# Layer-normed gated cross-attention followed by a gated sign-weight linear layer

A Trainium2 kernel in raw Bass, and a series of changes to it. Each change is traced through the code, then its result is given.

The kernel handles the 32 batch elements as 16 pairs of 128 partitions, and each engine runs its own software-pipelined program: a peeled start, a two-step hardware loop and a peeled tail. The tensor engine makes keys, values, scores, transposes and the feed-forward product in eight PSUM banks; the scalar engine does exponentials, normalisation and copies; the vector engine does maxima, statistics, residuals and results; Pool makes the norm factors, divides the probabilities and normalises `x1`. The normalised `x1` is transposed and split into float16 parts `turned_hi` and `turned_lo`, which are multiplied by the float16 signs. `ctx_in`, `keys_values`, `up`, `x1`, `probs` and `probs_t` have two slots chosen by pair parity, while `turned_hi`, `turned_lo`, `ps_turned`, `ps_attn` and `ps_ffn` have one. Counting semaphores, one increment per pair or per half pair for most of them, order every producer, reader and overwriter.

## The reference

~~~python
import numpy as np
import jax
import jax.numpy as jnp
def _softmax(x, axis=-1):
    return jax.nn.softmax(x, axis=axis)
def _gelu(x):
    return jax.nn.gelu(x, approximate=True)
def _silu(x):
    return jax.nn.silu(x)
def _sigmoid(x):
    return jax.nn.sigmoid(x)
def _layernorm(x, axis=-1, eps=1e-05):
    m = jnp.mean(x, axis=axis, keepdims=True)
    v = jnp.var(x, axis=axis, keepdims=True)
    return (x - m) / jnp.sqrt(v + eps)
def _scatter_add(tgt, idx, src, axis=0):
    return tgt.at[idx].add(src)
def _segment_sum(src, seg, n):
    return jax.ops.segment_sum(src, seg, n)
kernel_name = 'mk_flamingo_gated_d1_seqx_r8_8cf8cb'
def setup_inputs(seed: int=0):
    np.random.seed(seed)
    _w = jnp.asarray
    def _rec_inputs():
        import jax
        import jax.numpy as jnp
        _rk = jax.random.key(seed)
        x = -0.0003929 + 0.9999 * jax.random.normal(jax.random.fold_in(_rk, 1), (32, 64, 512), jnp.float32)
        _lenS = 64 - jax.random.randint(jax.random.fold_in(_rk, 7), (32,), 0, max(1, 64 // 4) + 1, jnp.int32)
        _lenS2 = 64 - jax.random.randint(jax.random.fold_in(_rk, 8), (32,), 0, max(1, 64 // 4) + 1, jnp.int32)
        _ctx_1024P = jax.random.normal(jax.random.fold_in(_rk, 11), (32, 16, 128), jnp.float32)
        _ctx_1024c = jax.random.dirichlet(jax.random.fold_in(_rk, 511), 0.3 * jnp.ones((16,), jnp.float32), (32, 64))
        _ctx_1024t = jnp.einsum('bsk,bkd->bsd', _ctx_1024c, _ctx_1024P)
        _ctx_1024t = _ctx_1024t * jax.lax.rsqrt(jnp.mean(jnp.square(_ctx_1024t)) + 1e-12) * 0.953939
        ctx_1024 = -1.39393e-06 + 0.999914 * (_ctx_1024t + 0.3 * jax.random.normal(jax.random.fold_in(_rk, 611), (32, 64, 128), jnp.float32))
        _g = jax.random.normal(jax.random.fold_in(_rk, 9001), (2, 1), jnp.float32)
        _g = jnp.sign(_g) * jnp.maximum(jnp.abs(_g), 1.0) + (_g == 0) * 1.0
        g_xattn = _g[0]
        g_ffn = _g[1]
        return (x, ctx_1024, g_xattn, g_ffn)
    x, ctx_1024, g_xattn, g_ffn = _rec_inputs()
    def _L0_xattn_setup():
        import jax, jax.numpy as jnp
        import numpy as np
        import math
        DIM_V = 64
        key = jax.random.key(seed)
        k1, k2, k3, k4, k5, k6 = jax.random.split(key, 6)
        B, C, N, M = (8, DIM_V, 512, 128)
        pcd_up = jax.random.normal(k1, (B, C, N), dtype=jnp.float32)
        pcd_down = jax.random.normal(k2, (B, C, M), dtype=jnp.float32)
        s = 1.0 / math.sqrt(C)
        Wq = jax.random.normal(k3, (C, C), dtype=jnp.float32) * s
        Wk = jax.random.normal(k4, (C, C), dtype=jnp.float32) * s
        Wv = jax.random.normal(k5, (C, C), dtype=jnp.float32) * s
        Wskip = jax.random.normal(k6, (C, C), dtype=jnp.float32) * s
        return {'pcd_up': pcd_up, 'pcd_down': pcd_down, 'Wq': Wq, 'Wk': Wk, 'Wv': Wv, 'Wskip': Wskip}
    _L0_xattn_all = _L0_xattn_setup()
    _L0_xattn_in = {k: v for k, v in _L0_xattn_all.items() if k in ('Wq', 'Wk', 'Wv', 'Wskip')}
    del _L0_xattn_all
    def _L0_ffn_setup():
        import jax, jax.numpy as jnp
        import numpy as np
        import math
        IN_DIM = 512
        FEATURES = 512
        BATCH, SEQ = (8, 256)
        key = jax.random.key(seed)
        kx, kk = jax.random.split(key)
        x = jax.random.normal(kx, (BATCH, SEQ, IN_DIM), dtype=jnp.float32)
        kernel = jax.random.randint(kk, (IN_DIM, FEATURES), 0, 2) > 0
        scale = jnp.asarray(1.0 / math.sqrt(IN_DIM), dtype=jnp.float32)
        return {'x': x, 'kernel': kernel, 'scale': scale}
    _L0_ffn_all = _L0_ffn_setup()
    _L0_ffn_in = {k: v for k, v in _L0_ffn_all.items() if k in ('kernel', 'scale')}
    del _L0_ffn_all
    return {'x': x, 'ctx_1024': ctx_1024, 'g_xattn': g_xattn, 'g_ffn': g_ffn, 'L0_xattn_Wq': _L0_xattn_in['Wq'], 'L0_xattn_Wk': _L0_xattn_in['Wk'], 'L0_xattn_Wv': _L0_xattn_in['Wv'], 'L0_xattn_Wskip': _L0_xattn_in['Wskip'], 'L0_ffn_kernel': _L0_ffn_in['kernel'], 'L0_ffn_scale': _L0_ffn_in['scale']}
def reference(x, ctx_1024, g_xattn, g_ffn, L0_xattn_Wq, L0_xattn_Wk, L0_xattn_Wv, L0_xattn_Wskip, L0_ffn_kernel, L0_ffn_scale):
    import jax
    import jax.numpy as jnp
    def _L0_xattn_ref(pcd_up, pcd_down, Wq, Wk, Wv, Wskip):
        import jax, jax.numpy as jnp
        import numpy as np
        import math
        DIM_V = 64
        q = jnp.einsum('oc,bcn->bon', Wq, pcd_up)
        k = jnp.einsum('oc,bcm->bom', Wk, pcd_down)
        v = jnp.einsum('oc,bcm->bom', Wv, pcd_down)
        C = q.shape[1]
        scale = jnp.sqrt(jnp.asarray(C, dtype=q.dtype))
        energy = jnp.einsum('bcn,bcm->bnm', q, k) / scale
        attention = jax.nn.softmax(energy, axis=-1)
        x = jnp.einsum('bnm,bcm->bcn', attention, v)
        skip = jnp.einsum('oc,bcn->bon', Wskip, pcd_up)
        return skip + x
    def _L0_ffn_ref(x, kernel, scale):
        import jax, jax.numpy as jnp
        import numpy as np
        import math
        IN_DIM = 512
        FEATURES = 512
        BATCH, SEQ = (8, 256)
        w = kernel.astype(x.dtype) * 2.0 - 1.0
        return scale * jnp.einsum('bsi,if->bsf', x, w)
    x = x + jnp.tanh(g_xattn[0]) * _L0_xattn_ref(_layernorm(x, axis=-1), ctx_1024, L0_xattn_Wq, L0_xattn_Wk, L0_xattn_Wv, L0_xattn_Wskip)
    x = x + jnp.tanh(g_ffn[0]) * _L0_ffn_ref(_layernorm(x, axis=-1), L0_ffn_kernel, L0_ffn_scale)
    return x
_drawn_inputs = setup_inputs
def setup_inputs(seed=0):
    import zlib
    import numpy as np
    out = dict(_drawn_inputs(seed))
    spreads = {}
    factors = {}
    for name, (base, spread) in spreads.items():
        noise = np.random.default_rng([zlib.crc32(name.encode()), seed]).standard_normal(out[name].shape)
        drawn = base * np.exp(spread * noise) if base else spread * noise
        out[name] = jnp.asarray(drawn.astype(out[name].dtype))
    for name, factor in factors.items():
        out[name] = (out[name] * factor).astype(out[name].dtype)
    return out
~~~

## The kernel

This version passes the check below.

~~~python
from contextlib import ExitStack
import concourse.bass as bass
from concourse import mybir
F32 = mybir.dt.float32
F16 = mybir.dt.float16
U8 = mybir.dt.uint8
ALU = mybir.AluOpType
ACT = mybir.ActivationFunctionType
AX_X = mybir.AxisListType.X
P = 128
EPS = 1e-5
def live(count):
    return not isinstance(count, int) or count > 0
def flamingo_gated_block(nc, x, ctx, g_xattn, g_ffn, Wq, Wk, Wv, Wskip, signs, scale, out):
    B, C, N = x.shape
    M = ctx.shape[2]
    PAIRS = B * C // P
    NT = N // P
    WARM_UP = 7
    assert 2 * C == P and M == P and N == 4 * P and PAIRS % 2 == 0 and PAIRS >= 8
    x_pairs = x.rearrange("(t b) c n -> (b c) t n", b=2)
    ctx_pairs = ctx.rearrange("(t b) c m -> (b c) t m", b=2)
    out_pairs = out.rearrange("(t b) c n -> (b c) t n", b=2)
    halves = [slice(0, C), slice(C, 2 * C)]
    with ExitStack() as stack:
        def sbuf(name, shape, dtype=F32):
            return stack.enter_context(nc.sbuf_tensor(name, shape, dtype))
        def bank(name, shape):
            return stack.enter_context(nc.psum_tensor(name, shape, F32))
        def sem(name):
            return stack.enter_context(nc.semaphore(name))
        ident = sbuf("ident", [P, P])
        minus_half = sbuf("minus_half", [P, 2])
        wq_sb = sbuf("wq_sb", [C, C])
        wk_sb = sbuf("wk_sb", [C, C])
        wskip_twice = sbuf("wskip_twice", [C, 2, C])
        wv_twice = sbuf("wv_twice", [C, 2, C])
        gates = sbuf("gates", [P, 4])
        tanh_gates = sbuf("tanh_gates", [P, 2])
        ffn_gain = sbuf("ffn_gain", [P, 1])
        signs_raw = sbuf("signs_raw", [P, NT, N], U8)
        signs_sb = sbuf("signs_sb", [P, NT, N], F16)
        score_w = sbuf("score_w", [P, P])
        skip_w = sbuf("skip_w", [P, P])
        value_w = sbuf("value_w", [P, P])
        x_all = sbuf("x_all", [P, PAIRS, N])
        ctx_in = sbuf("ctx_in", [P, 2, M])
        keys_values = sbuf("keys_values", [P, 2, 2, P])
        up = sbuf("up", [P, 2, N])
        x1 = sbuf("x1", [P, 2, N])
        minus_max = sbuf("minus_max", [P, 2, NT])
        sums = sbuf("sums", [P, 2, NT])
        inv_sums = sbuf("inv_sums", [P, 2, NT])
        probs = sbuf("probs", [P, 2, 2, NT, M])
        probs_t = sbuf("probs_t", [P, 2, 2, N])
        moments = sbuf("moments", [P, 2, 6])
        mean_var = sbuf("mean_var", [P, 2, 2])
        var_eps = sbuf("var_eps", [P, 2])
        minus_mean = sbuf("minus_mean", [P, 2])
        rstd = sbuf("rstd", [P, 2])
        shift = sbuf("shift", [P, 2])
        x1_normed = sbuf("x1_normed", [P, NT, P])
        turned_hi = sbuf("turned_hi", [P, NT, P], F16)
        turned_lo = sbuf("turned_lo", [P, NT, P], F16)
        ps_scores = [bank(f"ps_scores{b}", [P, NT, M]) for b in range(2)]
        ps_probs_t = [bank(f"ps_probs_t{b}", [P, N]) for b in range(2)]
        ps_attn = bank("ps_attn", [P, N])
        ps_turned = bank("ps_turned", [P, NT, P])
        ps_ffn = bank("ps_ffn", [P, N])
        ps_kv = bank("ps_kv", [P, 4, P])
        setup_banks = [b[:, 0, :] for b in (ps_scores[0], ps_turned)] + [ps_probs_t[1][:, 0:C]]
        score_w_loaded = sem("score_w_loaded")
        w_loaded = sem("w_loaded")
        gates_loaded = sem("gates_loaded")
        signs_loaded = sem("signs_loaded")
        x_loaded = [sem(f"x_loaded{k}") for k in range(2)]
        ctx_loaded = [sem(f"ctx_loaded{k}") for k in range(2)]
        stored = sem("stored")
        consts_set = sem("consts_set")
        ident_ready = sem("ident_ready")
        tanh_ready = sem("tanh_ready")
        gain_ready = sem("gain_ready")
        w_products = sem("w_products")
        w_ready = sem("w_ready")
        first_keys_made = sem("first_keys_made")
        first_keys_ready = sem("first_keys_ready")
        signs_ready = sem("signs_ready")
        kv_made = sem("kv_made")
        attn_made = sem("attn_made")
        ffn_made = sem("ffn_made")
        x1_turned = sem("x1_turned")
        kv_ready = sem("kv_ready")
        up_ready = sem("up_ready")
        hi_ready = sem("hi_ready")
        probs_t0_ready = sem("probs_t0_ready")
        probs_t1_ready = sem("probs_t1_ready")
        lo_ready = sem("lo_ready")
        x_measured = sem("x_measured")
        x1_ready = sem("x1_ready")
        x1_measured = sem("x1_measured")
        out_ready = sem("out_ready")
        x1_normed_ready = sem("x1_normed_ready")
        scores_made = sem("scores_made")
        max_ready = sem("max_ready")
        exp_ready = sem("exp_ready")
        inv_ready = sem("inv_ready")
        probs_ready = sem("probs_ready")
        probs_turned = sem("probs_turned")
        aggregated = sem("aggregated")
        stats_ready = sem("stats_ready")
        rstd_made = sem("rstd_made")
        norm_ready = sem("norm_ready")
        moments_seen = sem("moments_seen")
        norm_seen = sem("norm_seen")
        block = stack.enter_context(nc.Block())
        def norms_in(t):
            if isinstance(t, int):
                return slice(0 if t + 2 < PAIRS else 1, 2 if t >= 1 else 1)
            return slice(0, 2)
        @block.sync
        def _(sp):
            def load_x(t, par):
                if live(t - 1):
                    sp.wait_ge(x_measured, t - 1)
                sp.dma_start(x_all[:, t, :], x_pairs[:, t, :]).then_inc(x_loaded[par], 16)
            def load_ctx(t, par):
                if live(t - 1):
                    sp.wait_ge(kv_made, t - 1)
                sp.dma_start(ctx_in[:, par, :], ctx_pairs[:, t, :]).then_inc(ctx_loaded[par], 16)
            def load(t, par):
                load_x(t, par)
                load_ctx(t, par)
            def store(t):
                sp.wait_ge(out_ready, t + 1)
                sp.dma_start(out_pairs[:, t, :], x_all[:, t, :]).then_inc(stored, 16)
            load_x(0, 0)
            sp.dma_start(wk_sb[:, :], Wk).then_inc(score_w_loaded, 16)
            sp.dma_start(wq_sb[:, :], Wq).then_inc(score_w_loaded, 16)
            load_ctx(0, 0)
            load_x(1, 1)
            twice = [C, 2, C]
            sp.dma_start(wv_twice[:, :, :], Wv[:, None, :].broadcast_to(twice)).then_inc(w_loaded, 16)
            sp.dma_start(wskip_twice[:, :, :], Wskip[:, None, :].broadcast_to(twice)).then_inc(w_loaded, 16)
            load_ctx(1, 1)
            sp.dma_start(signs_raw[:, :, :], signs.rearrange("(k p) f -> p k f", p=P)).then_inc(signs_loaded, 16)
            LAG = 7
            for t in range(2, LAG):
                load(t, t % 2)
            with sp.Fori(LAG, PAIRS - 2, 2) as t:
                for odd in range(2):
                    load(t + odd, (LAG + odd) % 2)
                    store(t + odd - LAG)
            for t in range(PAIRS - 1, PAIRS):
                load(t, t % 2)
            for t in range(PAIRS - 1 - LAG, PAIRS):
                store(t)
            sp.wait_ge(stored, 16 * PAIRS)
        @block.tensor
        def _(pe):
            def kv(t, par):
                pe.wait_ge(ctx_loaded[par], 16 * (t // 2 + 1) if isinstance(t, int) else (t - par) * 8 + 16)
                if live(t):
                    pe.wait_ge(kv_ready, t)
                pe.matmul(ps_kv[:, 0, :], score_w[:, :], ctx_in[:, par, :], start=True, stop=True)
                pe.matmul(ps_kv[:, 1, :], ctx_in[:, par, :], value_w[:, :], start=True, stop=True).then_inc(kv_made, 1)
            def first_keys():
                pe.wait_ge(ctx_loaded[0], 16)
                pe.wait_ge(w_ready, 1)
                pe.matmul(ps_kv[:, 0, :], score_w[:, :], ctx_in[:, 0, :], start=True, stop=True).then_inc(first_keys_made, 1)
            def first_values():
                pe.wait_ge(w_ready, 3)
                pe.matmul(ps_kv[:, 1, :], ctx_in[:, 0, :], value_w[:, :], start=True, stop=True).then_inc(kv_made, 1)
            def keep_warm(count):
                for _ in range(count):
                    pe.matmul(ps_ffn[:, 0:P], ident[:, :], ident[:, :], start=True, stop=True)
            def scores(t, b, par):
                if b == 0:
                    pe.wait_ge(up_ready, t + 1)
                    if live(t):
                        pe.wait_ge(kv_ready, t + 1)
                    else:
                        pe.wait_ge(first_keys_ready, 1)
                if live(2 * t + b - 1):
                    pe.wait_ge(exp_ready, 2 * t + b - 1)
                half = halves[b]
                for j in range(NT):
                    mm = pe.matmul(ps_scores[b][:, j, :], up[half, par, j * P:(j + 1) * P],
                                   keys_values[half, par, 0, :], start=True, stop=True)
                mm.then_inc(scores_made, 1)
            def values(t, par):
                pe.wait_ge(probs_t0_ready, t + 1)
                pe.wait_ge(probs_t1_ready, t + 1)
                for b, half in enumerate(halves):
                    mm = pe.matmul(ps_attn[half, :], keys_values[:, par, 1, half], probs_t[:, par, b, :],
                                   start=False, stop=True, skip_group_check=True)
                mm.then_inc(attn_made, 1)
            def ffn(t):
                pe.wait_ge(hi_ready, t + 1)
                pe.wait_ge(lo_ready, t + 1)
                if live(t):
                    pe.wait_ge(out_ready, t)
                for part in (turned_hi, turned_lo):
                    for k in range(NT):
                        mm = pe.matmul(ps_ffn[:, :], part[:, k, :], signs_sb[:, k, :],
                                       start=part is turned_hi and k == 0, stop=part is turned_lo and k == NT - 1)
                mm.then_inc(ffn_made, 1)
            def skip(t, par):
                if live(t):
                    pe.wait_ge(x1_ready, t)
                pe.matmul(ps_attn[:, :], skip_w[:, :], up[:, par, :], start=True, stop=False, skip_group_check=True)
            def turn_probs(t, b, par):
                pe.wait_ge(probs_ready, 2 * t + b + 1)
                for j in range(NT):
                    mm = pe.transpose(ps_probs_t[b][:, j * P:(j + 1) * P], probs[:, par, b, j, :], ident[:, :])
                mm.then_inc(probs_turned, 1)
            def turn_x1(t):
                pe.wait_ge(x1_normed_ready, t + 1)
                for k in range(NT):
                    mm = pe.transpose(ps_turned[:, k, :], x1_normed[:, k, :], ident[:, :])
                mm.then_inc(x1_turned, 1)
            def step(t, par, peeled=True):
                now = not peeled or 0 <= t < PAIRS
                before = not peeled or 1 <= t <= PAIRS
                if now:
                    scores(t, 0, par)
                if before:
                    turn_probs(t - 1, 1, 1 - par)
                if now:
                    scores(t, 1, par)
                if not peeled or t >= 3:
                    ffn(t - 3)
                if before:
                    values(t - 1, 1 - par)
                if not peeled or 2 <= t <= PAIRS + 1:
                    turn_x1(t - 2)
                if not peeled or t + 1 < PAIRS:
                    kv(t + 1, 1 - par)
                if now:
                    turn_probs(t, 0, par)
                    skip(t, par)
            pe.wait_ge(ident_ready, 2)
            keep_warm(WARM_UP)
            pe.wait_ge(score_w_loaded, 32)
            for b, half in enumerate(halves):
                mm = pe.matmul(setup_banks[0][half, half], wk_sb[:, :], wq_sb[:, :], start=True, stop=True)
            mm.then_inc(w_products, 1)
            keep_warm(2)
            first_keys()
            scores(0, 0, 0)
            pe.wait_ge(w_loaded, 32)
            for k, w in ((1, wv_twice), (2, wskip_twice)):
                pe.transpose(setup_banks[k][:, 0:C], w[:, :, :].rearrange("o b c -> o (b c)"),
                             ident[0:C, 0:C]).then_inc(w_products, 1)
            scores(0, 1, 0)
            first_values()
            skip(0, 0)
            kv(1, 1)
            keep_warm(4)
            scores(1, 0, 1)
            turn_probs(0, 0, 0)
            scores(1, 1, 1)
            turn_probs(0, 1, 0)
            kv(2, 0)
            values(0, 0)
            turn_probs(1, 0, 1)
            skip(1, 1)
            step(2, 0)
            pe.wait_ge(signs_ready, 1)
            for t in range(3, 5):
                step(t, t % 2)
            with pe.Fori(5, PAIRS - 2, 2) as t:
                for odd in range(2):
                    step(t + odd, (1 + odd) % 2, peeled=False)
            for t in range(PAIRS - 1, PAIRS + 3):
                step(t, t % 2)
        @block.scalar
        def _(act):
            def head(t):
                act.wait_ge(x1_turned, t + 1)
                if live(t):
                    act.wait_ge(ffn_made, t)
                nc.scalar.activation(turned_hi[:, :, :], ps_turned[:, :, :], ACT.Copy).then_inc(hi_ready, 1)
            def exponentials(t, b, par):
                act.wait_ge(max_ready, 2 * t + b + 1)
                for j in range(NT):
                    last = nc.scalar.activation(probs[:, par, b, j, :], ps_scores[b][:, j, :], ACT.Exp,
                                                bias=minus_max[:, b, j:j + 1], accum_out=sums[:, b, j:j + 1])
                last.then_inc(exp_ready, 1)
            def copy_kv(t, par):
                act.wait_ge(kv_made, t + 1)
                if live(t - 1):
                    act.wait_ge(attn_made, t - 1)
                nc.scalar.activation(keys_values[:, par, :, :], ps_kv[:, 0:2, :], ACT.Copy).then_inc(kv_ready, 1)
            def normalize(t, par):
                act.wait_ge(norm_ready, t + 1)
                nc.scalar.activation(up[:, par, :], x_all[:, t, :], ACT.Identity, bias=shift[:, 0:1],
                                     scale=rstd[:, 0:1]).then_inc(up_ready, 1)
            def copy_probs(t, par):
                act.wait_ge(probs_turned, 2 * t + 1)
                if live(t - 1):
                    act.wait_ge(attn_made, t - 1)
                nc.scalar.activation(probs_t[:, par, 0, :], ps_probs_t[0][:, :], ACT.Copy).then_inc(probs_t0_ready, 1)
            def step(t, par, peeled=True):
                now = not peeled or 0 <= t < PAIRS
                if now:
                    exponentials(t, 0, par)
                    exponentials(t, 1, par)
                if not peeled or t + 1 < PAIRS:
                    normalize(t + 1, 1 - par)
                    copy_kv(t + 1, 1 - par)
                if not peeled or 2 <= t <= PAIRS + 1:
                    head(t - 2)
                if now:
                    copy_probs(t, par)
            normalize(0, 0)
            act.wait_ge(first_keys_made, 1)
            nc.scalar.activation(keys_values[:, 0, 0, :], ps_kv[:, 0, :], ACT.Copy).then_inc(first_keys_ready, 1)
            act.wait_ge(gates_loaded, 48)
            nc.scalar.activation(tanh_gates[:, :], gates[:, 0:2], ACT.Tanh).then_inc(tanh_ready, 1)
            normalize(1, 1)
            exponentials(0, 0, 0)
            act.wait_ge(kv_made, 1)
            nc.scalar.activation(keys_values[:, 0, 1, :], ps_kv[:, 1, :], ACT.Copy).then_inc(kv_ready, 1)
            copy_kv(1, 1)
            exponentials(0, 1, 0)
            normalize(2, 0)
            copy_probs(0, 0)
            exponentials(1, 0, 1)
            exponentials(1, 1, 1)
            copy_kv(2, 0)
            copy_probs(1, 1)
            step(2, 0)
            with act.Fori(3, PAIRS - 2, 2) as t:
                for odd in range(2):
                    step(t + odd, (1 + odd) % 2, peeled=False)
            for t in range(PAIRS - 1, PAIRS + 2):
                step(t, t % 2)
        @block.vector
        def _(dve):
            def rest(t):
                dve.wait_ge(hi_ready, t + 1)
                nc.vector.tensor_tensor(turned_lo[:, :, :], ps_turned[:, :, :], turned_hi[:, :, :],
                                        ALU.subtract).then_inc(lo_ready, 1)
            def maxima(t, b):
                dve.wait_ge(scores_made, 2 * t + b + 1)
                nc.vector.tensor_reduce(minus_max[:, b, :], ps_scores[b][:, :, :], AX_X, ALU.max,
                                        negate=True).then_inc(max_ready, 1)
            def measure_x(t, par):
                dve.wait_ge(x_loaded[par], 16 * (t // 2 + 1) if isinstance(t, int) else (t - par) * 8 + 16)
                nc.vector.bn_stats(moments[:, 0, :], x_all[:, t, :]).then_inc(x_measured, 1)
            def residual(t, par):
                if live(t - 1):
                    dve.wait_ge(out_ready, t - 1)
                dve.wait_ge(attn_made, t + 1)
                nc.vector.tensor_tensor(x1[:, par, :], ps_attn[:, :], x_all[:, t, :], ALU.add).then_inc(x1_ready, 1)
            def measure_x1(t, par):
                dve.wait_ge(x1_ready, t + 1)
                nc.vector.bn_stats(moments[:, 1, :], x1[:, par, :]).then_inc(x1_measured, 1)
            def statistics(t):
                cols = norms_in(t)
                if cols.start == 0:
                    dve.wait_ge(x_measured, t + 3)
                if cols.stop == 2:
                    dve.wait_ge(x1_measured, t)
                if live(t + 2):
                    dve.wait_ge(norm_ready, t + 2)
                dve.sem_inc(moments_seen, 1)
                if cols.start == 0:
                    last = nc.vector.bn_aggr(mean_var[:, 0, :], moments[:, 0, :])
                if cols.stop == 2:
                    last = nc.vector.bn_aggr(mean_var[:, 1, :], moments[:, 1, :])
                last.then_inc(aggregated, 1)
                dve.wait_ge(aggregated, t + 3)
                nc.vector.tensor_scalar(minus_mean[:, cols], mean_var[:, cols, 0], -1.0, None, ALU.mult)
                nc.vector.tensor_scalar(var_eps[:, cols], mean_var[:, cols, 1], EPS, None,
                                        ALU.add).then_inc(stats_ready, 1)
            def invert(t, b):
                if live(2 * t + b - 1):
                    dve.wait_ge(probs_ready, 2 * t + b - 1)
                dve.wait_ge(exp_ready, 2 * t + b + 1)
                nc.vector.reciprocal(inv_sums[:, b, :], sums[:, b, :]).then_inc(inv_ready, 1)
            def result(t, par):
                dve.wait_ge(ffn_made, t + 1)
                nc.vector.scalar_tensor_tensor(out=x_all[:, t, :], in0=ps_ffn[:, :], scalar=ffn_gain[:, 0:1],
                                               in1=x1[:, par, :], op0=ALU.mult, op1=ALU.add).then_inc(out_ready, 1)
            def copy_probs(t, par):
                dve.wait_ge(probs_turned, 2 * t + 2)
                if live(t - 1):
                    dve.wait_ge(attn_made, t - 1)
                nc.vector.tensor_copy(probs_t[:, par, 1, :], ps_probs_t[1][:, :]).then_inc(probs_t1_ready, 1)
            def step(t, par, peeled=True):
                now = not peeled or 0 <= t < PAIRS
                before = not peeled or 1 <= t <= PAIRS
                if now:
                    maxima(t, 0)
                if before:
                    copy_probs(t - 1, 1 - par)
                if now:
                    maxima(t, 1)
                    invert(t, 0)
                if not peeled or t + 2 < PAIRS:
                    measure_x(t + 2, par)
                if not peeled or t >= 3:
                    result(t - 3, 1 - par)
                if before:
                    residual(t - 1, 1 - par)
                if now:
                    invert(t, 1)
                if before:
                    measure_x1(t - 1, 1 - par)
                if not peeled or 2 <= t <= PAIRS + 1:
                    rest(t - 2)
                if not peeled or t <= PAIRS:
                    statistics(t)
            def block_diagonal(w, k):
                dve.wait_ge(w_products, k + 1)
                for half in halves:
                    last = nc.vector.tensor_scalar(w[half, half], setup_banks[k][half, half if k == 0 else slice(0, C)],
                                                   tanh_gates[half, 0:1] if k else float(C) ** -0.5, None, ALU.mult)
                last.then_inc(w_ready, 1)
            nc.vector.memset(minus_half[:, :], -0.5).then_inc(consts_set, 1)
            for w in (score_w, skip_w, value_w):
                nc.vector.memset(w[:, :], 0.0).then_inc(consts_set, 1)
            step(-2, 0)
            dve.wait_ge(consts_set, 4)
            block_diagonal(score_w, 0)
            step(-1, 1)
            dve.wait_ge(tanh_ready, 1)
            nc.vector.tensor_tensor(ffn_gain[:, :], tanh_gates[:, 1:2], gates[:, 2:3], ALU.mult).then_inc(gain_ready, 1)
            maxima(0, 0)
            block_diagonal(value_w, 1)
            block_diagonal(skip_w, 2)
            dve.wait_ge(gain_ready, 1)
            maxima(0, 1)
            measure_x(2, 0)
            statistics(0)
            invert(0, 0)
            invert(0, 1)
            maxima(1, 0)
            maxima(1, 1)
            copy_probs(0, 0)
            invert(1, 0)
            measure_x(3, 1)
            residual(0, 0)
            invert(1, 1)
            measure_x1(0, 0)
            statistics(1)
            step(2, 0)
            with dve.Fori(3, PAIRS - 4, 2) as t:
                for odd in range(2):
                    step(t + odd, (1 + odd) % 2, peeled=False)
            for t in range(PAIRS - 3, PAIRS + 3):
                step(t, t % 2)
        @block.gpsimd
        def _(pool):
            def norm_factors(t):
                cols = norms_in(t)
                pool.wait_ge(stats_ready, t + 3)
                if live(t + 2) and (not isinstance(t, int) or t + 1 < PAIRS):
                    pool.wait_ge(up_ready, t + 2)
                nc.gpsimd.tensor_tensor(rstd[:, cols], var_eps[:, cols], minus_half[:, cols],
                                        ALU.pow).then_inc(rstd_made, 1)
                pool.wait_ge(rstd_made, t + 3)
                nc.gpsimd.tensor_tensor(shift[:, cols], minus_mean[:, cols], rstd[:, cols],
                                        ALU.mult).then_inc(norm_ready, 1)
            def normalize_x1(t, par):
                pool.wait_ge(norm_ready, t + 4)
                if live(t):
                    pool.wait_ge(x1_turned, t)
                pool.sem_inc(norm_seen, 1)
                nc.gpsimd.tensor_scalar(x1_normed[:, :, :].rearrange("p k n -> p (k n)"), x1[:, par, :],
                                        rstd[:, 1:2], shift[:, 1:2], ALU.mult, ALU.add).then_inc(x1_normed_ready, 1)
            def divide(t, b, par):
                pool.wait_ge(inv_ready, 2 * t + b + 1)
                nc.gpsimd.tensor_tensor(probs[:, par, b, :, :], probs[:, par, b, :, :],
                                        inv_sums[:, b, :, None].broadcast_to([P, NT, M]),
                                        ALU.mult).then_inc(probs_ready, 1)
            def step(t, par, peeled=True):
                if not peeled or 0 <= t < PAIRS:
                    divide(t, 0, par)
                    divide(t, 1, par)
                if not peeled or t <= PAIRS:
                    norm_factors(t)
                if not peeled or 1 <= t <= PAIRS:
                    normalize_x1(t - 1, 1 - par)
            nc.gpsimd.memset(ident[:, :], 0.0).then_inc(ident_ready, 1)
            pool.wait_ge(ident_ready, 1)
            nc.gpsimd.affine_select(out=ident[:, :], in_=ident[:, :], compare_op=ALU.not_equal, fill=1.0, base=0,
                                    pattern=[[-1, P]], channel_multiplier=1).then_inc(ident_ready, 1)
            for k, scalar in enumerate((g_xattn, g_ffn, scale)):
                pool.dma_start(gates[:, k:k + 1], scalar[None, :].broadcast_to([P, 1])).then_inc(gates_loaded, 16)
            pool.wait_ge(consts_set, 1)
            step(-2, 0)
            step(-1, 1)
            pool.wait_ge(signs_loaded, 16)
            for k in range(NT):
                last = nc.gpsimd.tensor_scalar(signs_sb[:, k, :], signs_raw[:, k, :], 2.0, -1.0, ALU.mult, ALU.add)
            last.then_inc(signs_ready, 1)
            norm_factors(0)
            divide(0, 0, 0)
            divide(0, 1, 0)
            step(1, 1)
            step(2, 0)
            with pool.Fori(3, PAIRS - 4, 2) as t:
                for odd in range(2):
                    step(t + odd, (1 + odd) % 2, peeled=False)
            for t in range(PAIRS - 3, PAIRS + 2):
                step(t, t % 2)
_INS = ["x", "ctx_1024", "g_xattn", "g_ffn", "L0_xattn_Wq", "L0_xattn_Wk", "L0_xattn_Wv", "L0_xattn_Wskip",
        "L0_ffn_kernel", "L0_ffn_scale"]
def kernel(**inputs):
    import numpy as np
    import concourse.bacc as bacc
    from concourse.bass_utils import run_bass_kernel_spmd as run
    nc = bacc.Bacc("TRN2", target_bir_lowering=False, num_devices=1)
    arrays, args = {}, []
    for name in _INS:
        a = np.ascontiguousarray(inputs[name])
        arrays[f"in_{name}"] = a
        args.append(nc.dram_tensor(f"in_{name}", a.shape, mybir.dt.from_np(a.dtype), kind="ExternalInput").ap())
    shape = inputs["x"].shape
    args.append(nc.dram_tensor("out", shape, F32, kind="ExternalOutput").ap())
    flamingo_gated_block(nc, *args)
    return run(nc, [arrays], core_ids=[0]).results[0]["out"]
~~~

## The check

Each version is built for the chip and then run in the instruction-level simulator with its race detector on. The run must end, and the outputs must be finite and agree with the reference within bounds. A version can fail by a data race (a PSUM bank conflict among them), a semaphore race, a deadlock, NaN or inf, wrong values, a read of memory that it has not written, or a refusal by the build. The simulator fills memory that was never written with NaN and refuses most reads of bytes that still belong to an earlier tile.

## Change 1, to the kernel above

~~~diff
--- before.py
+++ after.py
@@ -16,6 +16,7 @@
     M = ctx.shape[2]
     PAIRS = B * C // P
     NT = N // P
+    LAST = PAIRS - 1
     WARM_UP = 7
     assert 2 * C == P and M == P and N == 4 * P and PAIRS % 2 == 0 and PAIRS >= 8
     x_pairs = x.rearrange("(t b) c n -> (b c) t n", b=2)
@@ -68,6 +69,7 @@
         ps_turned = bank("ps_turned", [P, NT, P])
         ps_ffn = bank("ps_ffn", [P, N])
         ps_kv = bank("ps_kv", [P, 4, P])
+        ps_last_ffn = ps_scores[0][:, :, :].rearrange("p k m -> p (k m)")
         setup_banks = [b[:, 0, :] for b in (ps_scores[0], ps_turned)] + [ps_probs_t[1][:, 0:C]]
         score_w_loaded = sem("score_w_loaded")
         w_loaded = sem("w_loaded")
@@ -87,6 +89,7 @@
         signs_ready = sem("signs_ready")
         kv_made = sem("kv_made")
         attn_made = sem("attn_made")
+        head_used = sem("head_used")
         ffn_made = sem("ffn_made")
         x1_turned = sem("x1_turned")
         kv_ready = sem("kv_ready")
@@ -194,16 +197,18 @@
                     mm = pe.matmul(ps_attn[half, :], keys_values[:, par, 1, half], probs_t[:, par, b, :],
                                    start=False, stop=True, skip_group_check=True)
                 mm.then_inc(attn_made, 1)
+            def ffn_part(t, part, sums_to, made):
+                turned, ready = ((turned_hi, hi_ready), (turned_lo, lo_ready))[part]
+                pe.wait_ge(ready, t + 1)
+                for k in range(NT):
+                    mm = pe.matmul(sums_to[:, :], turned[:, k, :], signs_sb[:, k, :],
+                                   start=part == 0 and k == 0, stop=part == 1 and k == NT - 1)
+                mm.then_inc(made, 1)
             def ffn(t):
-                pe.wait_ge(hi_ready, t + 1)
-                pe.wait_ge(lo_ready, t + 1)
                 if live(t):
                     pe.wait_ge(out_ready, t)
-                for part in (turned_hi, turned_lo):
-                    for k in range(NT):
-                        mm = pe.matmul(ps_ffn[:, :], part[:, k, :], signs_sb[:, k, :],
-                                       start=part is turned_hi and k == 0, stop=part is turned_lo and k == NT - 1)
-                mm.then_inc(ffn_made, 1)
+                ffn_part(t, 0, ps_ffn, head_used)
+                ffn_part(t, 1, ps_ffn, ffn_made)
             def skip(t, par):
                 if live(t):
                     pe.wait_ge(x1_ready, t)
@@ -271,14 +276,33 @@
             with pe.Fori(5, PAIRS - 2, 2) as t:
                 for odd in range(2):
                     step(t + odd, (1 + odd) % 2, peeled=False)
-            for t in range(PAIRS - 1, PAIRS + 3):
-                step(t, t % 2)
+            scores(LAST, 0, 1)
+            turn_probs(LAST - 1, 1, 0)
+            scores(LAST, 1, 1)
+            ffn(LAST - 3)
+            values(LAST - 1, 0)
+            turn_probs(LAST, 0, 1)
+            turn_x1(LAST - 2)
+            skip(LAST, 1)
+            turn_probs(LAST, 1, 1)
+            pe.wait_ge(out_ready, LAST - 2)
+            ffn_part(LAST - 2, 0, ps_ffn, head_used)
+            values(LAST, 1)
+            ffn_part(LAST - 2, 1, ps_ffn, ffn_made)
+            turn_x1(LAST - 1)
+            pe.wait_ge(out_ready, LAST - 1)
+            ffn_part(LAST - 1, 0, ps_ffn, head_used)
+            pe.wait_ge(lo_ready, LAST)
+            turn_x1(LAST)
+            ffn_part(LAST - 1, 1, ps_ffn, ffn_made)
+            ffn_part(LAST, 0, ps_last_ffn, head_used)
+            ffn_part(LAST, 1, ps_last_ffn, ffn_made)
         @block.scalar
         def _(act):
             def head(t):
                 act.wait_ge(x1_turned, t + 1)
                 if live(t):
-                    act.wait_ge(ffn_made, t)
+                    act.wait_ge(head_used, t)
                 nc.scalar.activation(turned_hi[:, :, :], ps_turned[:, :, :], ACT.Copy).then_inc(hi_ready, 1)
             def exponentials(t, b, par):
                 act.wait_ge(max_ready, 2 * t + b + 1)
@@ -333,12 +357,18 @@
             with act.Fori(3, PAIRS - 2, 2) as t:
                 for odd in range(2):
                     step(t + odd, (1 + odd) % 2, peeled=False)
-            for t in range(PAIRS - 1, PAIRS + 2):
-                step(t, t % 2)
+            exponentials(LAST, 0, 1)
+            exponentials(LAST, 1, 1)
+            copy_probs(LAST, 1)
+            head(LAST - 2)
+            head(LAST - 1)
+            head(LAST)
         @block.vector
         def _(dve):
             def rest(t):
                 dve.wait_ge(hi_ready, t + 1)
+                if live(t):
+                    dve.wait_ge(ffn_made, t)
                 nc.vector.tensor_tensor(turned_lo[:, :, :], ps_turned[:, :, :], turned_hi[:, :, :],
                                         ALU.subtract).then_inc(lo_ready, 1)
             def maxima(t, b):
@@ -379,9 +409,9 @@
                     dve.wait_ge(probs_ready, 2 * t + b - 1)
                 dve.wait_ge(exp_ready, 2 * t + b + 1)
                 nc.vector.reciprocal(inv_sums[:, b, :], sums[:, b, :]).then_inc(inv_ready, 1)
-            def result(t, par):
+            def result(t, par, product=ps_ffn):
                 dve.wait_ge(ffn_made, t + 1)
-                nc.vector.scalar_tensor_tensor(out=x_all[:, t, :], in0=ps_ffn[:, :], scalar=ffn_gain[:, 0:1],
+                nc.vector.scalar_tensor_tensor(out=x_all[:, t, :], in0=product[:, :], scalar=ffn_gain[:, 0:1],
                                                in1=x1[:, par, :], op0=ALU.mult, op1=ALU.add).then_inc(out_ready, 1)
             def copy_probs(t, par):
                 dve.wait_ge(probs_turned, 2 * t + 2)
@@ -449,8 +479,27 @@
             with dve.Fori(3, PAIRS - 4, 2) as t:
                 for odd in range(2):
                     step(t + odd, (1 + odd) % 2, peeled=False)
-            for t in range(PAIRS - 3, PAIRS + 3):
+            for t in range(PAIRS - 3, LAST):
                 step(t, t % 2)
+            maxima(LAST, 0)
+            copy_probs(LAST - 1, 0)
+            maxima(LAST, 1)
+            invert(LAST, 0)
+            result(LAST - 3, 0)
+            invert(LAST, 1)
+            residual(LAST - 1, 0)
+            measure_x1(LAST - 1, 0)
+            copy_probs(LAST, 1)
+            statistics(LAST)
+            rest(LAST - 2)
+            residual(LAST, 1)
+            measure_x1(LAST, 1)
+            statistics(LAST + 1)
+            result(LAST - 2, 1)
+            rest(LAST - 1)
+            rest(LAST)
+            result(LAST - 1, 0)
+            result(LAST, 1, ps_last_ffn)
         @block.gpsimd
         def _(pool):
             def norm_factors(t):
~~~

The change splits `ffn` into two passes, lets `head` wait on `head_used`, and writes out a reordered tail for the tensor, scalar and vector engines. Two things are to be checked: whether every increment that `residual(LAST, 1)` awaits on `out_ready` can come before it in the vector order, and whether `turned_hi` is rewritten only after its `ffn_part` matmuls have read it.

With 16 pairs `LAST` is 15, so `residual(LAST, 1)` issues `dve.wait_ge(out_ready, t - 1)` for 14. Only `result` increments `out_ready`. Vector steps 3 to 14 hold `result(0)` to `result(11)`, and the tail adds `result(LAST - 3, 0)`, which makes 13. The fourteenth increment is on `result(LAST - 2, 1)`, placed after this wait on the same queue, and the PSUM page of the Trainium skill calls that queue strict FIFO. The vector engine waits for itself.

The others close behind it. The tensor engine stops at `pe.wait_ge(out_ready, LAST - 1)`, also 14, so `turn_x1(LAST)` never gives `head(LAST)` its sixteenth `x1_turned`. Pool lacks the nineteenth `stats_ready`, and `store(13)` lacks `out_ready` 14.

For `turned_hi`, `head(t)` awaits `head_used` at t, raised by the last high-part matmul of pair t - 1, so that rewrite is ordered. A second fault is that `statistics(LAST + 1)` precedes `rest(LAST - 1)`, leaving Pool's `norm_factors(16)` unordered against `normalize_x1(14)`. It lies behind the blocked wait, so the deadlock comes first.

Verdict: it deadlocks.

Result: the version deadlocked.

~~~text
DeadlockException: Deadlock detected!
simulate(): machine quiescent with 7 timeline(s) still parked — deadlock:
  Core 0: DVE waits for an instruction of its own.
  The program has branches, so an instruction said to be still to come may never run.
  Core 0: DVE is stuck at I-1150 (EventSemaphore, just before kernel.py:385): out_ready (Sem132) is 13 and must be >= 14. DVE I-1162 (TensorScalarPtr, kernel.py:414) would add 1, but comes 7 instructions after this wait, on the same engine; 2 more instructions would add to it.
  Core 0: PE is stuck at I-596 (EventSemaphore, just before kernel.py:204): out_ready (Sem132) is 13 and must be >= 14. DVE I-1162 (TensorScalarPtr, kernel.py:414) would add 1, but comes 7 instructions after I-1150, where DVE is stuck; 2 more instructions would add to it.
[cut]
~~~

## Change 2, to the kernel above

This one passes the check and is taken as given; a later change starts from it.

~~~diff
--- before.py
+++ after.py
@@ -339,6 +339,8 @@
         def _(dve):
             def rest(t):
                 dve.wait_ge(hi_ready, t + 1)
+                if live(t):
+                    dve.wait_ge(ffn_made, t)
                 nc.vector.tensor_tensor(turned_lo[:, :, :], ps_turned[:, :, :], turned_hi[:, :, :],
                                         ALU.subtract).then_inc(lo_ready, 1)
             def maxima(t, b):
@@ -349,7 +351,7 @@
                 dve.wait_ge(x_loaded[par], 16 * (t // 2 + 1) if isinstance(t, int) else (t - par) * 8 + 16)
                 nc.vector.bn_stats(moments[:, 0, :], x_all[:, t, :]).then_inc(x_measured, 1)
             def residual(t, par):
-                if live(t - 1):
+                if live(t - 1) and par < 2:
                     dve.wait_ge(out_ready, t - 1)
                 dve.wait_ge(attn_made, t + 1)
                 nc.vector.tensor_tensor(x1[:, par, :], ps_attn[:, :], x_all[:, t, :], ALU.add).then_inc(x1_ready, 1)
~~~

## Change 3, on top of change 2

~~~diff
--- before.py
+++ after.py
@@ -16,6 +16,7 @@
     M = ctx.shape[2]
     PAIRS = B * C // P
     NT = N // P
+    LAST = PAIRS - 1
     WARM_UP = 7
     assert 2 * C == P and M == P and N == 4 * P and PAIRS % 2 == 0 and PAIRS >= 8
     x_pairs = x.rearrange("(t b) c n -> (b c) t n", b=2)
@@ -47,7 +48,7 @@
         ctx_in = sbuf("ctx_in", [P, 2, M])
         keys_values = sbuf("keys_values", [P, 2, 2, P])
         up = sbuf("up", [P, 2, N])
-        x1 = sbuf("x1", [P, 2, N])
+        x1 = sbuf("x1", [P, 3, N])
         minus_max = sbuf("minus_max", [P, 2, NT])
         sums = sbuf("sums", [P, 2, NT])
         inv_sums = sbuf("inv_sums", [P, 2, NT])
@@ -68,6 +69,7 @@
         ps_turned = bank("ps_turned", [P, NT, P])
         ps_ffn = bank("ps_ffn", [P, N])
         ps_kv = bank("ps_kv", [P, 4, P])
+        ps_last_ffn = ps_scores[0][:, :, :].rearrange("p k m -> p (k m)")
         setup_banks = [b[:, 0, :] for b in (ps_scores[0], ps_turned)] + [ps_probs_t[1][:, 0:C]]
         score_w_loaded = sem("score_w_loaded")
         w_loaded = sem("w_loaded")
@@ -87,6 +89,7 @@
         signs_ready = sem("signs_ready")
         kv_made = sem("kv_made")
         attn_made = sem("attn_made")
+        head_used = sem("head_used")
         ffn_made = sem("ffn_made")
         x1_turned = sem("x1_turned")
         kv_ready = sem("kv_ready")
@@ -194,16 +197,18 @@
                     mm = pe.matmul(ps_attn[half, :], keys_values[:, par, 1, half], probs_t[:, par, b, :],
                                    start=False, stop=True, skip_group_check=True)
                 mm.then_inc(attn_made, 1)
+            def ffn_part(t, part, sums_to, made):
+                turned, ready = ((turned_hi, hi_ready), (turned_lo, lo_ready))[part]
+                pe.wait_ge(ready, t + 1)
+                for k in range(NT):
+                    mm = pe.matmul(sums_to[:, :], turned[:, k, :], signs_sb[:, k, :],
+                                   start=part == 0 and k == 0, stop=part == 1 and k == NT - 1)
+                mm.then_inc(made, 1)
             def ffn(t):
-                pe.wait_ge(hi_ready, t + 1)
-                pe.wait_ge(lo_ready, t + 1)
                 if live(t):
                     pe.wait_ge(out_ready, t)
-                for part in (turned_hi, turned_lo):
-                    for k in range(NT):
-                        mm = pe.matmul(ps_ffn[:, :], part[:, k, :], signs_sb[:, k, :],
-                                       start=part is turned_hi and k == 0, stop=part is turned_lo and k == NT - 1)
-                mm.then_inc(ffn_made, 1)
+                ffn_part(t, 0, ps_ffn, head_used)
+                ffn_part(t, 1, ps_ffn, ffn_made)
             def skip(t, par):
                 if live(t):
                     pe.wait_ge(x1_ready, t)
@@ -271,14 +276,33 @@
             with pe.Fori(5, PAIRS - 2, 2) as t:
                 for odd in range(2):
                     step(t + odd, (1 + odd) % 2, peeled=False)
-            for t in range(PAIRS - 1, PAIRS + 3):
-                step(t, t % 2)
+            scores(LAST, 0, 1)
+            turn_probs(LAST - 1, 1, 0)
+            scores(LAST, 1, 1)
+            ffn(LAST - 3)
+            values(LAST - 1, 0)
+            turn_probs(LAST, 0, 1)
+            turn_x1(LAST - 2)
+            skip(LAST, 1)
+            turn_probs(LAST, 1, 1)
+            pe.wait_ge(out_ready, LAST - 2)
+            ffn_part(LAST - 2, 0, ps_ffn, head_used)
+            values(LAST, 1)
+            ffn_part(LAST - 2, 1, ps_ffn, ffn_made)
+            turn_x1(LAST - 1)
+            pe.wait_ge(out_ready, LAST - 1)
+            ffn_part(LAST - 1, 0, ps_ffn, head_used)
+            pe.wait_ge(lo_ready, LAST)
+            turn_x1(LAST)
+            ffn_part(LAST - 1, 1, ps_ffn, ffn_made)
+            ffn_part(LAST, 0, ps_last_ffn, head_used)
+            ffn_part(LAST, 1, ps_last_ffn, ffn_made)
         @block.scalar
         def _(act):
             def head(t):
                 act.wait_ge(x1_turned, t + 1)
                 if live(t):
-                    act.wait_ge(ffn_made, t)
+                    act.wait_ge(head_used, t)
                 nc.scalar.activation(turned_hi[:, :, :], ps_turned[:, :, :], ACT.Copy).then_inc(hi_ready, 1)
             def exponentials(t, b, par):
                 act.wait_ge(max_ready, 2 * t + b + 1)
@@ -381,9 +405,9 @@
                     dve.wait_ge(probs_ready, 2 * t + b - 1)
                 dve.wait_ge(exp_ready, 2 * t + b + 1)
                 nc.vector.reciprocal(inv_sums[:, b, :], sums[:, b, :]).then_inc(inv_ready, 1)
-            def result(t, par):
+            def result(t, par, product=ps_ffn):
                 dve.wait_ge(ffn_made, t + 1)
-                nc.vector.scalar_tensor_tensor(out=x_all[:, t, :], in0=ps_ffn[:, :], scalar=ffn_gain[:, 0:1],
+                nc.vector.scalar_tensor_tensor(out=x_all[:, t, :], in0=product[:, :], scalar=ffn_gain[:, 0:1],
                                                in1=x1[:, par, :], op0=ALU.mult, op1=ALU.add).then_inc(out_ready, 1)
             def copy_probs(t, par):
                 dve.wait_ge(probs_turned, 2 * t + 2)
@@ -451,8 +475,27 @@
             with dve.Fori(3, PAIRS - 4, 2) as t:
                 for odd in range(2):
                     step(t + odd, (1 + odd) % 2, peeled=False)
-            for t in range(PAIRS - 3, PAIRS + 3):
+            for t in range(PAIRS - 3, LAST):
                 step(t, t % 2)
+            maxima(LAST, 0)
+            copy_probs(LAST - 1, 0)
+            maxima(LAST, 1)
+            invert(LAST, 0)
+            result(LAST - 3, 0)
+            invert(LAST, 1)
+            residual(LAST - 1, 0)
+            measure_x1(LAST - 1, 0)
+            copy_probs(LAST, 1)
+            statistics(LAST)
+            rest(LAST - 2)
+            residual(LAST, 2)
+            measure_x1(LAST, 2)
+            statistics(LAST + 1)
+            result(LAST - 2, 1)
+            rest(LAST - 1)
+            rest(LAST)
+            result(LAST - 1, 0)
+            result(LAST, 2, ps_last_ffn)
         @block.gpsimd
         def _(pool):
             def norm_factors(t):
@@ -506,8 +549,11 @@
             with pool.Fori(3, PAIRS - 4, 2) as t:
                 for odd in range(2):
                     step(t + odd, (1 + odd) % 2, peeled=False)
-            for t in range(PAIRS - 3, PAIRS + 2):
+            for t in range(PAIRS - 3, PAIRS):
                 step(t, t % 2)
+            pool.wait_ge(x1_normed_ready, LAST)
+            norm_factors(PAIRS)
+            normalize_x1(LAST, 2)
 _INS = ["x", "ctx_1024", "g_xattn", "g_ffn", "L0_xattn_Wq", "L0_xattn_Wk", "L0_xattn_Wv", "L0_xattn_Wskip",
         "L0_ffn_kernel", "L0_ffn_scale"]
 def kernel(**inputs):
~~~

The change splits `ffn`, adds a third `x1` slot for the last pair, and writes out the tensor, vector and Pool tails, leaving the scalar engine's steps. Two things are to be checked: whether the scalar order of `head(LAST - 2)` before `copy_probs(LAST, 1)` fits the new tensor and vector waits, and whether `ps_last_ffn` is written only after the last reads of `ps_scores[0]`.

In scalar step 15, both `exponentials` precede `head(13)`, which precedes `copy_probs(15, 1)`. `head(13)` needs `x1_turned` 14 from `turn_x1(LAST - 2)` and `head_used` 13 from `ffn(LAST - 3)`. Both stand in the tensor queue before `values(LAST, 1)`, the first tensor wait for `probs_t0_ready` 16. On the vector queue, `rest(LAST - 2)` needs `hi_ready` 14 from that `head`, and the first vector wait that needs `values(LAST, 1)` is in the later `residual(LAST, 2)`. Nothing that `head(13)` awaits depends on the copy behind it.

`ps_scores[0]` is last read by `maxima(15, 0)` and `exponentials(15, 0)`. `max_ready` 31 orders the first before the second, and `exp_ready` 31, `inv_ready` 31 and `probs_ready` 31 lead to `turn_probs(LAST, 0, 1)`. That stands ahead of `ffn_part(LAST, 0, ps_last_ffn, head_used)`, so both reads are finished.

`result(LAST, 2, ps_last_ffn)` awaits `ffn_made` 16 and reads the slot that `residual(LAST, 2)` wrote. Pool's `pool.wait_ge(x1_normed_ready, LAST)` puts `normalize_x1(14)` before `norm_factors(PAIRS)`, so the `rstd` rewrite is ordered too.

Verdict: it passes the check.

Result: the version passed the check.

## Change 4, on top of change 3

~~~diff
--- before.py
+++ after.py
@@ -357,8 +357,12 @@
             with act.Fori(3, PAIRS - 2, 2) as t:
                 for odd in range(2):
                     step(t + odd, (1 + odd) % 2, peeled=False)
-            for t in range(PAIRS - 1, PAIRS + 2):
-                step(t, t % 2)
+            exponentials(LAST, 0, 1)
+            exponentials(LAST, 1, 1)
+            copy_probs(LAST, 1)
+            head(LAST - 2)
+            head(LAST - 1)
+            head(LAST)
         @block.vector
         def _(dve):
             def rest(t):
@@ -495,7 +499,7 @@
             rest(LAST - 1)
             rest(LAST)
             result(LAST - 1, 0)
-            result(LAST, 2, ps_last_ffn)
+            result(LAST, 1, ps_last_ffn)
         @block.gpsimd
         def _(pool):
             def norm_factors(t):
~~~

The change writes out the scalar engine's tail, with `copy_probs(LAST, 1)` ahead of the last three `head` calls, and passes 1 instead of 2 as the slot in the final `result`. Two things are to be checked: whether the new scalar order meets every wait on `probs_t0_ready` and `hi_ready`, and whether the `x1` slot that the final `result` reads holds the last pair's residual.

The scalar tail now runs `copy_probs(LAST, 1)` straight after both `exponentials`. It needs `probs_turned` 31 from `turn_probs(LAST, 0, 1)` and `attn_made` 14 from `values(13)`, and neither depends on `head(13)`. It raises `probs_t0_ready` to 16 for `values(LAST, 1)`. The three `head` calls then raise `hi_ready` to 14, 15 and 16, awaiting `x1_turned` 14, 15, 16 and `head_used` 13, 14, 15. Each of those is issued on the tensor queue ahead of the `ffn_part` that consumes that `head`. Every wait is met.

The last pair's residual is written by `residual(LAST, 2)` into `x1[:, 2, :]`, and `measure_x1(LAST, 2)` and `normalize_x1(LAST, 2)` read that slot. Slot 1 was last written by `residual(13, 1)`, and `residual(14, 0)` used slot 0. `result(LAST, 1, ps_last_ffn)` passes `par` 1, so `in1=x1[:, par, :]` is pair 13's residual, whose write the vector engine already waited for in `measure_x1(13, 1)`, and therefore no race.

The stored pair 15 is its own feed-forward product added to pair 13's residual, so batches 30 and 31 are wrong.

Verdict: it gives wrong values.

Result: the version gave wrong values.

~~~text
output 0 (32, 64, 512): relative error 2.827e-01 (under 2e-2 is asked for); farthest at (31, 33, 20): -4.987724781036377 for 3.8593742847442627
~~~
